# A change to a kernel

A Trainium2 kernel in Tile for eight cores. Each change is traced through the code before it is run; then its result is given, and at the end why.

## The inputs

From the reference program:

~~~python
kernel_name = 'mk_prb_d1_jaxref_r8_33caee'
~~~

The reference program's inputs, by name, type and shape, before any split over the cores:

~~~text
L0_attn_x: bfloat16 [1, 2048, 128]
L0_attn_Wq: bfloat16 [128, 128]
L0_attn_bq: bfloat16 [128]
L0_attn_Wk: bfloat16 [128, 128]
L0_attn_bk: bfloat16 [128]
L0_attn_Wv: bfloat16 [128, 128]
L0_attn_bv: bfloat16 [128]
L0_attn_Wo: bfloat16 [128, 128]
L0_attn_bo: bfloat16 [128]
L0_attn_U: bfloat16 [8, 8]
L0_attn_V: bfloat16 [8, 8]
L0_ffn_Wqkv: bfloat16 [6, 128, 3072]
L0_ffn_q_scale: bfloat16 [6, 64]
L0_ffn_k_scale: bfloat16 [6, 64]
L0_ffn_Wo: bfloat16 [6, 1024, 128]
L0_ffn_ln_g: bfloat16 [6, 128]
L0_ffn_ln_b: bfloat16 [6, 128]
L0_ffn_W1: bfloat16 [6, 128, 682]
L0_ffn_b1: bfloat16 [6, 682]
L0_ffn_W2: bfloat16 [6, 341, 128]
L0_ffn_b2: bfloat16 [6, 128]
~~~

## The kernel

This version passes the check below.

~~~python
import numpy as np
import ml_dtypes
from concourse import mybir
import concourse.bass as bass
F32 = mybir.dt.float32
BF = mybir.dt.bfloat16
I32 = mybir.dt.int32
AF = mybir.ActivationFunctionType
ALU = mybir.AluOpType
AX = mybir.AxisListType
PSUM = bass.MemoryType.PSUM
GRP = [list(range(8))]
NEG = -1.0e30
NL = 6
ORDER0 = ("bbbbvsvbsh" "aabbaabbahhvbbvaabbvhvaah"
          "BsaaBBsBBvsBaasBvsABsBpsAAsAAsAMAMAMA")
ORDER = ("bMbMbMbMvvbh" "aabbaabbEahEhvEbbvaaEbbEvhMMEaaMvh"
         "BEaaBBMEBBvEMBaaMBvMABEBpMXAAMMXAXAMXAMXMXAXAXA")
FORDER = "fffEEEEfff"
_SH = ("core_a", "core_b", "hbm")
def input_shard_spec():
    return {
        "L0_attn_Wq": (_SH, None),
        "L0_attn_bq": (_SH,),
        "L0_attn_Wk": (_SH, None),
        "L0_attn_bk": (_SH,),
        "L0_attn_Wv": (_SH, None),
    }
class _Pack:
    def __init__(self):
        self.n = 0
        self.parts = []
        self.loc = {}
    def add(self, name, arr):
        arr = np.asarray(arr, np.float32)
        full = np.zeros((128, arr.shape[1]), np.float32)
        full[: arr.shape[0]] = arr
        self.loc[name] = (self.n, arr.shape[1])
        self.parts.append(full)
        self.n += arr.shape[1]
    def array(self):
        return np.concatenate(self.parts, 1)
def _consts():
    b = _Pack()
    p = np.arange(128)
    b.add("ident", np.eye(128))
    q = p % 32
    kk = np.arange(64)
    ok = (kk[None] >= q[:, None]) & (kk[None] <= q[:, None] + 32)
    b.add("maskS", np.where(ok, 0.0, NEG))
    b.add("cmat", np.eye(128) - 1.0 / 128)
    b.add("ones", np.ones((128, 2)) / 128.0)
    b.add("bones", np.stack([p < 64, p >= 64], 1))
    R = np.zeros((8, 128))
    R[p % 8, p] = 1
    b.add("R", R)
    b.add("bmask", (p[:, None] // 8) == (np.arange(128)[None] // 8))
    bm2 = np.zeros((16, 4, 3, 8))
    for g in range(4):
        if g % 2 == 0:
            bm2[g * 4:g * 4 + 8, g] = 1
    b.add("bm2", bm2.reshape(16, -1))
    f = _Pack()
    half = np.arange(0, 64, 2.0)
    inv = 1.0 / 10000.0 ** (half / 64)
    base = (half + 25.6) / 89.6
    base = np.concatenate([base, base])
    inv = np.concatenate([inv, inv])
    sgn = np.where(np.arange(64) < 32, -1.0, 1.0)
    tb = np.zeros((128, 3, 4, 64))
    for t in range(3):
        pos = (p + 128 * t) if t < 2 else (p % 32 - 32)
        ang = pos[:, None] * inv[None]
        sc = base[None] ** (pos[:, None] / 16.0)
        tb[:, t, 0] = np.cos(ang) * sc * 8.0
        tb[:, t, 1] = np.cos(ang) / sc
        tb[:, t, 2] = sgn * np.sin(ang) * sc * 8.0
        tb[:, t, 3] = sgn * np.sin(ang) / sc
    f.add("tb", tb.reshape(128, -1))
    r = p % 32
    nm = np.zeros((128, 4))
    nm[:, 0] = np.where((r >= 17) & (r < 25), -1.0, 0.0)
    nm[:, 1] = np.where((r >= 9) & (r < 17), -1.0, 0.0)
    nm[:, 2] = (r == 0)
    f.add("nm", nm)
    cores = []
    for c in range(8):
        k = _Pack()
        okc = ok.copy()
        if c == 0:
            okc[:32, :32] = False
        k.add("maskS0", np.where(okc, 0.0, NEG))
        sx = np.zeros((128, 8, 128))
        if c > 0:
            sx[:, c - 1] = np.eye(128)
        k.add("selx", sx.reshape(128, -1))
        k.add("flag", np.full((128, 2), float(c > 0)))
        cores.append(k.array())
    return b, f, k.loc, np.stack(cores)
def kernel(tc, ins, outs):
    nc = tc.nc
    V, S, G, T = nc.vector, nc.scalar, nc.gpsimd, nc.tensor
    x = ins["L0_attn_x"][0]
    out = outs[0][0]
    bp, fp, kloc, karr = _consts()
    bt = nc.inline_tensor(bp.array().astype(ml_dtypes.bfloat16), name="cst_b")
    ft = nc.inline_tensor(fp.array().astype(np.float32), name="cst_f")
    idt = nc.inline_tensor(np.eye(128).astype(np.float32), name="cst_i")
    kt = nc.inline_tensor(karr.astype(ml_dtypes.bfloat16), name="cst_k")
    pid = nc.partition_id()
    prv = (pid + 7) % 8
    from contextlib import ExitStack
    with ExitStack() as es:
        es.enter_context(tc.manual_schedule(engines={mybir.EngineType.PE}))
        cp = es.enter_context(tc.tile_pool(name="cst", bufs=1))
        wp = es.enter_context(tc.tile_pool(name="wts", bufs=1))
        sp = es.enter_context(tc.tile_pool(name="work", bufs=2))
        sp1 = es.enter_context(tc.tile_pool(name="work1", bufs=1))
        ap_ = es.enter_context(tc.tile_pool(name="awork", bufs=2))
        pb = es.enter_context(tc.tile_pool(name="psb", bufs=4, space=PSUM))
        pa = es.enter_context(tc.tile_pool(name="psa", bufs=1, space=PSUM))
        def bank(nm):
            return pb.tile([128, 512], F32, name=nm, tag="b")
        def bankb(nm):
            return pb.tile([128, 1024], BF, name=nm, tag="b")
        cb = cp.tile([128, bp.n], BF, name="cb")
        cf = cp.tile([128, fp.n], F32, name="cf")
        ck = cp.tile([128, karr.shape[2]], BF, name="ck")
        xo = cp.tile([128, 2, 128], BF, name="xo")
        xh = cp.tile([64, 128], BF, name="xh")
        xo2 = cp.tile([128, 2, 128], BF, name="xo2")
        idf = cp.tile([128, 128], F32, name="idf")
        nc.sync.dma_start(out=xo[:], in_=x[bass.ds(pid * 256, 256), :].rearrange("(t p) c -> p t c", p=128))
        nc.sync.dma_start(out=xh[:], in_=x[bass.ds(prv * 256 + 192, 64), :])
        nc.scalar.dma_start(out=idf[:], in_=idt[:, :])
        nc.scalar.dma_start(out=cb[:], in_=bt[:, :])
        def C(n, rows=128):
            o, w = bp.loc[n]
            return cb[0:rows, o:o + w]
        def CF(n, rows=128):
            o, w = fp.loc[n]
            return cf[0:rows, o:o + w]
        def CK(n):
            o, w = kloc[n]
            return ck[:, o:o + w]
        ident, identf = C("ident"), idf[:]
        Wqkv = [wp.tile([128, 3072], BF, name=f"wqkv{l}", tag="wqkv", bufs=2) for l in range(NL)]
        Wo = [wp.tile([128, 8, 128], BF, name=f"wo{l}") for l in range(NL)]
        W1 = [wp.tile([128, 682], BF, name=f"w1{l}") for l in range(NL)]
        W2 = [wp.tile([128, 3, 128], BF, name=f"w2{l}") for l in range(NL)]
        cols = wp.tile([128, 12, NL], BF, name="cols")
        sct = wp.tile([128, NL, 2, 64], BF, name="sct")
        ZQ = [wp.tile([128, 2, 512], BF, name=f"ZQ{g}") for g in range(4)]
        zv = wp.tile([128, 16, 2, 128], BF, name="zv")
        G.memset(cols[:], 0.0)
        G.memset(zv[:], 0.0)
        G.memset(zv[:, :, 0, 8:9], 1.0)
        G.memset(zv[:, :, 1, 40:41], 1.0)
        for g in range(4):
            G.memset(ZQ[g][0:64, 1, :], 0.0)
            G.memset(ZQ[g][64:128, 0, :], 0.0)
        SZ = [128, 128, 85]
        def load_w(l):
            if l == 0:
                for c in (0, 1, 2):
                    nc.sync.dma_start(out=Wqkv[l][:, c * 1024:c * 1024 + 1024], in_=ins["L0_ffn_Wqkv"][l, :, c * 1024:c * 1024 + 1024])
            else:
                nc.sync.dma_start(out=Wqkv[l][:], in_=ins["L0_ffn_Wqkv"][l])
        def load_r(l):
            nc.sync.dma_start(out=Wo[l][:], in_=ins["L0_ffn_Wo"][l].rearrange("(c p) o -> p c o", p=128))
            nc.sync.dma_start(out=W1[l][:], in_=ins["L0_ffn_W1"][l])
            nc.sync.dma_start(out=W2[l][:, 0:2, :], in_=ins["L0_ffn_W2"][l, 0:256, :].rearrange("(c p) o -> p c o", p=128))
            nc.sync.dma_start(out=W2[l][0:85, 2, :], in_=ins["L0_ffn_W2"][l, 256:341, :])
        def load_small():
            for j, n in ((0, "q"), (1, "k")):
                src = ins[f"L0_ffn_{n}_scale"][:, :].unsqueeze(0)
                nc.sync.dma_start(out=sct[:, :, j, :], in_=src.to_broadcast([128, NL, 64]))
        def load_cols():
            for i in range(2):
                for c in range(3):
                    o = 341 * i + 128 * c
                    nc.sync.dma_start(out=cols[0:SZ[c], 3 * i + c, :], in_=ins["L0_ffn_b1"][:, o:o + SZ[c]].rearrange("l p -> p l"))
            for i, n in enumerate(("ln_g", "ln_b", "b2")):
                nc.sync.dma_start(out=cols[:, 6 + i, :], in_=ins["L0_ffn_" + n].rearrange("l p -> p l"))
        wq = wp.tile([16, 3, 128], BF, name="wq")
        bqk = wp.tile([16, 2], BF, name="bqk")
        uv = wp.tile([8, 2, 8], BF, name="uv")
        wof = wp.tile([128, 128], BF, name="wof")
        bcol = wp.tile([128, 2], BF, name="bcol")
        def load_a():
            for i, n in enumerate(("Wq", "Wk", "Wv")):
                nc.scalar.dma_start(out=wq[:, i, :], in_=ins["L0_attn_" + n][:, :])
            nc.scalar.dma_start(out=bqk[:, 0:1], in_=ins["L0_attn_bq"][:].unsqueeze(1))
            nc.scalar.dma_start(out=bqk[:, 1:2], in_=ins["L0_attn_bk"][:].unsqueeze(1))
            nc.scalar.dma_start(out=uv[:, 0, :], in_=ins["L0_attn_U"][:, :])
            nc.scalar.dma_start(out=uv[:, 1, :], in_=ins["L0_attn_V"][:, :])
        def load_a2():
            nc.sync.dma_start(out=wof[:], in_=ins["L0_attn_Wo"][:, :])
            nc.sync.dma_start(out=bcol[:, 0:1], in_=ins["L0_attn_bv"][:].unsqueeze(1))
            nc.sync.dma_start(out=bcol[:, 1:2], in_=ins["L0_attn_bo"][:].unsqueeze(1))
        load_w(0)
        nc.sync.dma_start(out=cf[:], in_=ft[:, :])
        nc.sync.dma_start(out=ck[:], in_=kt[bass.ds(pid, 1)].rearrange("o p f -> (o p) f"))
        load_small()
        load_a()
        load_r(0)
        load_w(1)
        load_cols()
        load_a2()
        for l in range(1, NL):
            load_r(l)
        for l in range(2, NL):
            load_w(l)
        nc.sync.dma_start(out=xo2[:], in_=x[bass.ds(pid * 256, 256), :].rearrange("(p t) c -> p t c", t=2))
        def rsqrt(dst, s, np_, n, nm, tg="", E=None):
            E = E or V
            y = sp.tile([128, n], F32, name=f"rsy{nm}", tag=f"rsy{n}{tg}")
            t = sp.tile([128, n], F32, name=f"rst{nm}", tag=f"rst{n}{tg}")
            E.tensor_scalar(y[0:np_].bitcast(I32), s.bitcast(I32), -0.5, float(0x5F3759DF), op0=ALU.mult, op1=ALU.add)
            if E is G:
                for i in range(2):
                    G.tensor_tensor(t[0:np_], y[0:np_], y[0:np_], op=ALU.mult)
                    G.tensor_tensor(t[0:np_], t[0:np_], s, op=ALU.mult)
                    G.tensor_scalar(t[0:np_], t[0:np_], -0.5, 1.5, op0=ALU.mult, op1=ALU.add)
                    G.tensor_tensor(dst if i == 1 else y[0:np_], t[0:np_], y[0:np_], op=ALU.mult)
                return
            for i in range(2):
                E.scalar_tensor_tensor(t[0:np_], y[0:np_], -0.5, y[0:np_], op0=ALU.mult, op1=ALU.mult)
                E.tensor_tensor(t[0:np_], t[0:np_], s, op=ALU.mult)
                E.scalar_tensor_tensor(dst if i == 1 else y[0:np_], t[0:np_], 1.5, y[0:np_], op0=ALU.add, op1=ALU.mult)
        def ln_tok(src, np_, n, dst, nm):
            mv = sp.tile([128, n, 2], F32, name=f"mv{nm}", tag=f"mv{nm}")
            st = sp.tile([128, n, 6], F32, name=f"st{nm}", tag=f"st{nm}")
            for i in range(n):
                V.bn_stats(st[0:np_, i, :], src[0:np_, i, :])
                V.bn_aggr(mv[0:np_, i, :], st[0:np_, i, :])
            ve = sp.tile([128, n], F32, name=f"ve{nm}", tag=f"ve{nm}")
            rs = sp.tile([128, n], F32, name=f"rr{nm}", tag=f"rr{nm}")
            V.tensor_scalar(ve[0:np_], mv[0:np_, :, 1], 1e-5, None, op0=ALU.add)
            rsqrt(rs[0:np_], ve[0:np_], np_, n, nm, nm, V)
            for i in range(n):
                V.tensor_scalar(dst[0:np_, i, :], src[0:np_, i, :], mv[0:np_, i, 0:1], rs[0:np_, i:i + 1], op0=ALU.subtract, op1=ALU.mult)
        wmt = cp.tile([128, 512], BF, name="wmt")
        V.memset(wmt[:], 1.0)
        def warm(n, after=None):
            with ExitStack() as ws:
                ws.enter_context(tc.high_priority(-3000))
                wb = pa.tile([128, 512], F32, name="wb", tag="ax", bufs=3)
                for _ in range(n):
                    T.matmul(wb[:], wmt[:, 0:128], wmt[:], start=True, stop=True)
        warm(14)
        xno = cp.tile([128, 2, 128], F32, name="xno")
        ln_tok(xo, 128, 2, xno, "o")
        xhv = xh[:].unsqueeze(1)
        xnh = cp.tile([64, 1, 128], F32, name="xnh")
        ln_tok(xhv, 64, 1, xnh, "h")
        xT = sp.tile([128, 256], F32, name="xT0", tag="xT")
        p0 = bank("p0")
        for t in range(2):
            T.transpose(p0[:, t * 128:t * 128 + 128], xno[:, t, :], identf)
        warm(6, T.transpose(p0[:, 256:320], xnh[:, 0, :], idf[0:64, 0:64]).ins)
        V.tensor_copy(xT[:], p0[:, 0:256])
        flag = cp.tile([128, 1], F32, name="flagf")
        V.tensor_copy(flag[:], CK("flag")[:, 0:1])
        hx0 = sp.tile([128, 34], F32, name="hx0")
        V.tensor_scalar(hx0[:, 0:33], p0[:, 256 + 31:256 + 64], flag[:], None, op0=ALU.mult)
        xg = wp.tile([128, 8, 512], BF, name="xg")
        xs_ = cp.tile([128, 512], BF, name="xhl")
        V.tensor_copy(xs_[:, 0:256], p0[:, 0:256])
        V.tensor_tensor(xs_[:, 256:512], p0[:, 0:256], xs_[:, 0:256], op=ALU.subtract)
        with tc.collective(replica_groups=GRP, shared_outs=[xg[:]], sems=1) as cc:
            (recv,) = cc.sems
            cc.remote_dma_broadcast_einops(xg[:], xs_[:], remote_sem=recv, repeat="R p f -> S p R f")
            cc.wait_inc(recv, 16, acquire=[xg[:]])
        colf = cp.tile([128, 12, NL], F32, name="colf")
        b1f = cp.tile([128, 6, NL], F32, name="b1f")
        tabs = []
        for l in range(NL):
            tb = wp.tile([128, 3, 4, 64], BF, name=f"tb{l}")
            E = V if l == 0 else G
            tbc = CF("tb").rearrange("p (t j c) -> p t j c", t=3, j=4)
            E.tensor_tensor(tb[:, :, 0:2, :], tbc[:, :, 0:2, :], sct[:, l].unsqueeze(1).to_broadcast([128, 3, 2, 64]), op=ALU.mult)
            for i in range(2):
                E.tensor_tensor(tb[:, :, 2:4, 32 * i:32 * i + 32], tbc[:, :, 2:4, 32 * i:32 * i + 32],
                                sct[:, l, :, 32 - 32 * i:64 - 32 * i].unsqueeze(1).to_broadcast([128, 3, 2, 32]), op=ALU.mult)
            tabs.append(tb)
        def prep_b1():
            V.tensor_copy(colf[:], cols[:])
            V.tensor_copy(b1f[:], colf[:, 0:6, :])
            b1p = bank("b1p")
            for l in range(NL):
                for i in range(6):
                    off = 341 * (i // 3) + 128 * (i % 3)
                    n = SZ[i % 3]
                    T.matmul(b1p[0:n, l * 6 + i:l * 6 + i + 1], W1[l][:, off:off + n], cols[:, 7, l:l + 1], start=True, stop=True)
            for i in range(6):
                n = SZ[i % 3]
                pv_ = b1p[0:n, 0:36].rearrange("p (l i) -> p l i", l=NL)[:, :, i]
                V.tensor_tensor(b1f[0:n, i, :], pv_, colf[0:n, i, :], op=ALU.add)
        def exchange(mine, n, nm):
            return exchange_b(exchange_a(mine, n, nm), n, nm)
        def exchange_a(mine, n, nm):
            ev = sp.tile([128, 8, n], BF, name=f"ev{nm}", tag=f"ev{n}")
            with tc.collective(replica_groups=GRP, shared_outs=[ev[:]], sems=1) as cc:
                (recv,) = cc.sems
                cc.remote_dma_broadcast_einops(ev[:], mine[:], remote_sem=recv, repeat="R p f -> S p R f")
                cc.wait_inc(recv, 16, acquire=[ev[:]])
            return ev
        def exchange_b(ev, n, nm):
            hx = bank(f"hx{nm}")
            sx = CK("selx").rearrange("p (r c) -> p r c", r=8)
            for r in range(8):
                gate[nm[0]] = T.matmul(hx[:, 0:n], sx[:, r, :], ev[:, r, :], start=(r == 0), stop=(r == 7)).ins
            return hx
        def abank(nm):
            return pa.tile([128, 512], F32, name=nm, tag="ax", bufs=3)
        def amax(nm):
            return pa.tile([128, 512], F32, name=nm, tag="ax", bufs=3)
        wu = sp1.tile([128, 128], BF, name="wu")
        bvf = sp1.tile([128, 2], F32, name="bvf")
        YN = wp.tile([128, 16, 16], BF, name="YN")
        ZK = wp.tile([128, 2048], BF, name="ZK")
        BU = sp1.tile([128, 16, 8], BF, name="BU")
        BV = sp1.tile([128, 16, 8], BF, name="BV")
        def a_setup():
            pr = abank("prep")
            T.matmul(pr[:, 0:16], C("R", 8), uv[:].rearrange("p a b -> p (a b)"), start=True, stop=True)
            rep = sp1.tile([128, 2, 8], BF, name="rep")
            V.tensor_copy(rep[:], pr[:, 0:16].rearrange("p (a b) -> p a b", a=2))
            bm = C("bmask").rearrange("p (h r) -> p h r", h=16)
            V.tensor_tensor(BU[:], bm, rep[:, 0, :].unsqueeze(1).to_broadcast([128, 16, 8]), op=ALU.mult)
            V.tensor_tensor(BV[:], bm, rep[:, 1, :].unsqueeze(1).to_broadcast([128, 16, 8]), op=ALU.mult)
            BV2 = sp1.tile([16, 4, 32], BF, name="BV2")
            V.memset(BV2[:], 0.0)
            V.tensor_tensor(BV2[:, :, 1:25].rearrange("p g (i r) -> p g i r", i=3),
                            C("bm2", 16).rearrange("p (g i r) -> p g i r", g=4, i=3),
                            rep[0:16, 1, :].unsqueeze(1).unsqueeze(1).to_broadcast([16, 4, 3, 8]), op=ALU.mult)
            BV2f = BV2[:].rearrange("p g r -> p (g r)")
            yield
            pr2 = abank("prep2")
            T.matmul(pr2[:, 0:128], wq[:, 0, :], BV2f, start=True, stop=True)
            T.matmul(pr2[:, 128:256], wq[:, 1, :], BV2f, start=True, stop=True)
            T.matmul(pr2[:, 256:272], wq[:, 2, :], BV[0:16, 0:2, :].rearrange("p h r -> p (h r)"), start=True, stop=True)
            T.matmul(pr2[:, 280:281], BV2f, bqk[:, 0:1], start=True, stop=True)
            T.matmul(pr2[:, 281:282], BV2f, bqk[:, 1:2], start=True, stop=True)
            wz = sp1.tile([128, 2, 272], BF, name="wz")
            V.tensor_copy(wz[:, 0, :], pr2[:, 0:272])
            V.tensor_tensor(wz[:, 1, :], pr2[:, 0:272], wz[:, 0, :], op=ALU.subtract)
            zb = sp1.tile([128, 2], F32, name="zb")
            sq8 = float(1.0 / np.sqrt(np.float32(8.0)))
            V.tensor_scalar(zb[:, 0:1], pr2[:, 280:281], sq8, None, op0=ALU.mult)
            V.tensor_tensor(zb[:, 1:2], pr2[:, 281:282], CF("nm")[:, 2:3], op=ALU.add)
            yield
            for g in range(4):
                gs = slice(g * 512, g * 512 + 512)
                xhi_g = xg[:, 2 * g:2 * g + 2, 0:256]
                xlo_g = xg[:, 2 * g:2 * g + 2, 256:512]
                for qk in range(2):
                    pz = abank("pz")[:]
                    wsl = slice(qk * 128, qk * 128 + 128)
                    T.matmul(pz, wz[:, 0, wsl], xhi_g, start=True, stop=False)
                    T.matmul(pz, wz[:, 1, wsl], xhi_g, start=False, stop=False)
                    T.matmul(pz, wz[:, 0, wsl], xlo_g, start=False, stop=True)
                    zf = ap_.tile([128, 512], F32, name=f"zf{qk}{g}", tag="zf", bufs=1)
                    S.activation(zf[:], pz, AF.Identity, bias=zb[:, qk:qk + 1], scale=(sq8 if qk == 0 else 1.0))
                    zh = ap_.tile([128, 512], BF, name=f"zh{qk}{g}", tag="zh", bufs=1)
                    S.activation(zh[:], pz, AF.Identity, bias=zb[:, qk:qk + 1], scale=(sq8 if qk == 0 else 1.0))
                    if qk == 0:
                        for h in range(2):
                            r = slice(64 * h, 64 * h + 64)
                            V.scalar_tensor_tensor(ZQ[g][r, h, :], zh[r, :], CF("nm")[r, qk:qk + 1], zf[r, :], op0=ALU.mult, op1=ALU.add)
                    else:
                        V.scalar_tensor_tensor(ZK[:, gs], zh[:], CF("nm")[:, qk:qk + 1], zf[:], op0=ALU.mult, op1=ALU.add)
                yield
            pvz = abank("pvz")
            for t in range(16):
                T.matmul(pvz[:, t * 16:t * 16 + 16], xg[:, t // 2, (t % 2) * 128:(t % 2) * 128 + 128], wz[:, 0, 256:272], start=True, stop=True)
            for h in range(2):
                V.tensor_copy(zv[:, :, h, 32 * h:32 * h + 8], pvz[:, 0:256].rearrange("p (t h r) -> p t h r", t=16, h=2)[:, :, h])
            yield
        def a_oproj():
            pw1 = abank("pw1")
            pwt = pw1[:].bitcast(BF)
            T.transpose(pwt[:, 0:128], wof[:], ident)
            woT = sp1.tile([128, 128], BF, name="woT")
            V.tensor_copy(woT[:], pwt[:, 0:128])
            yield
            pw2 = abank("pw2")
            T.matmul(pw2[:, 0:128], BU[:].rearrange("p h r -> p (h r)"), woT[:], start=True, stop=True)
            T.matmul(pw2[:, 128:129], BV[:].rearrange("p h r -> p (h r)"), bcol[:, 0:1], start=True, stop=True)
            T.matmul(pw2[:, 129:130], ident, bcol[:, 1:2], start=True, stop=True)
            V.tensor_copy(wu[:], pw2[:, 0:128])
            V.tensor_copy(bvf[:, 0:1], pw2[:, 128:129])
            V.tensor_copy(bvf[:, 1:2], pw2[:, 129:130])
            yield
        nmbs = {}
        enext = [0]
        tail = [False]
        def a_pass1(qc):
            mp = ap_.tile([128, 2, 4, 4], F32, name=f"mp{qc}", tag="mp")
            for qt in range(4):
                for kc in range(4):
                    if tail[0]:
                        ps2 = [amax("ps0"), amax("ps1")]
                        for h in range(2):
                            r = slice(64 * h, 64 * h + 64)
                            T.matmul(ps2[h][:], ZQ[qc][r, h, qt * 128:qt * 128 + 128], ZK[r, kc * 512:kc * 512 + 512], start=True, stop=True)
                        for h in range(2):
                            V.tensor_reduce(mp[:, h, qt, kc:kc + 1], ps2[h][:], axis=AX.X, op=ALU.max)
                        yield
                        continue
                    for h in range(2):
                        ps = amax("ps")
                        T.matmul(ps[:], ZQ[qc][:, h, qt * 128:qt * 128 + 128], ZK[:, kc * 512:kc * 512 + 512], start=True, stop=True)
                        V.tensor_reduce(mp[:, h, qt, kc:kc + 1], ps[:], axis=AX.X, op=ALU.max)
                        yield
            nm_ = ap_.tile([128, 2, 4], F32, name=f"nm{qc}", tag="nm")
            V.tensor_reduce(nm_[:], mp[:], axis=AX.X, op=ALU.max, negate=True)
            nmb = ap_.tile([128, 8], BF, name=f"nmb{qc}", tag="nmb")
            V.tensor_copy(nmb[:], nm_[:].rearrange("p h q -> p (h q)"))
            nmbs[qc] = nmb
        def a_pass2(qc):
            nmb = nmbs[qc]
            pm = abank("pm")
            for h in range(2):
                for qt in range(4):
                    T.matmul(pm[64 * h:64 * h + 1, qt * 128:qt * 128 + 128], nmb[:, h * 4 + qt:h * 4 + qt + 1], ident, start=True, stop=True)
            for h in range(2):
                S.copy(ZQ[qc][64 * h:64 * h + 1, h, :], pm[64 * h:64 * h + 1, :])
            yield
            yield
            pv_ = pa.tile([128, 512], F32, name="pv", tag="av", bufs=1)
            prev = []
            def flush():
                kc, h, PA = prev.pop(0)
                T.matmul(pv_[:], zv[:, kc, h, :], PA[:], start=(kc == 0 and h == 0), stop=(kc == 15 and h == 1), skip_group_check=True)
            for kc in range(16):
                if tail[0]:
                    pes = [bank("pe0"), bank("pe1")]
                    PAs = [ap_.tile([128, 512], BF, name=f"PA{qc}{kc}{h}", tag="PA", bufs=6) for h in range(2)]
                    for h in range(2):
                        r = slice(64 * h, 64 * h + 64)
                        T.matmul(pes[h][:], ZK[r, kc * 128:kc * 128 + 128], ZQ[qc][r, h, :], start=True, stop=True)
                    for h in range(2):
                        S.activation(PAs[h][:], pes[h][:], AF.Exp)
                    while len(prev) > 2:
                        flush()
                    for h in range(2):
                        prev.append((kc, h, PAs[h]))
                    yield
                    continue
                for h in range(2):
                    if len(prev) == 3:
                        flush()
                    pe = abank("pe")
                    T.matmul(pe[:], ZK[:, kc * 128:kc * 128 + 128], ZQ[qc][:, h, :], start=True, stop=True)
                    PA = ap_.tile([128, 512], BF, name=f"PA{qc}{kc}{h}", tag="PA", bufs=6)
                    S.activation(PA[:], pe[:], AF.Exp)
                    prev.append((kc, h, PA))
                    yield
            while len(prev) > 1:
                flush()
            yield
            flush()
            ys = ap_.tile([64, 512], F32, name=f"ys{qc}", tag="ys")
            S.copy(ys[:], pv_[0:64, :])
            enext[0] = qc + 1
            yield
            pyt = abank("pyt")
            for qt in range(4):
                T.transpose(pyt[:, qt * 64:qt * 64 + 64], ys[:, qt * 128:qt * 128 + 128], idf[0:64, 0:64])
            pv4 = pyt[:, 0:256].rearrange("p (q h r) -> p q h r", q=4, h=2)
            rdy = ap_.tile([128, 4, 2], F32, name=f"rdy{qc}", tag="rdy")
            V.reciprocal(rdy[:], pv4[:, :, :, 8])
            V.tensor_tensor(YN[:, qc * 4:qc * 4 + 4, :].rearrange("p q (h r) -> p q h r", h=2), pv4[:, :, :, 0:8],
                            rdy[:].unsqueeze(3).to_broadcast([128, 4, 2, 8]), op=ALU.mult)
        done = {"s": 0, "M": 0}
        def s_all():
            yield from a_setup()
            done["s"] = 1
        def m_all():
            for qc in range(4):
                yield from a_pass1(qc)
                done["M"] = qc + 1
        def e_all():
            for qc in range(4):
                while done["M"] <= qc:
                    next(gens["M"], None)
                yield from a_pass2(qc)
        gens = {"s": s_all(), "M": m_all(), "E": e_all()}
        epos = [0]
        seg = []
        def pull(kd):
            if not done["s"]:
                kd = "s"
            elif kd == "s":
                kd = "M"
            elif kd in "EX" and done["M"] <= enext[0]:
                if kd == "E":
                    return
                kd = "M"
            if kd in "EX":
                kd = "E"
                epos[0] += 1
            next(gens[kd], None)
        gate = {}
        for l in range(NL):
            if l > 0:
                pay = sp.tile([128, 34], BF, name=f"pay{l}", tag="pay")
                V.tensor_copy(pay[:], xT[:, 222:256])
                eva = exchange_a(pay, 34, f"a{l}")
            xs = sp.tile([128, 288], BF, name=f"xs{l}", tag="xs")
            V.tensor_copy(xs[0:64, 160:288], xT[0:64, 128:256])
            S.copy(xs[64:128, 160:288], xT[64:128, 127:255])
            V.tensor_copy(xs[0:64, 32:160], xT[0:64, 0:128])
            S.copy(xs[64:128, 33:160], xT[64:128, 0:127])
            W = Wqkv[l]
            kT = sp.tile([128, 8, 288], BF, name=f"kT{l}", tag="kT", bufs=1)
            qT = sp.tile([128, 8, 256], BF, name=f"qT{l}", tag="qT", bufs=1)
            xn2 = sp.tile([128, 256], F32, name=f"x2{l}", tag="xT")
            VW = [sp.tile([128, 4, 512], BF, name=f"vw{l}{t}", tag=f"vw{t}") for t in range(2)]
            tb = tabs[l]
            Wv = W[:, 2048:3072].rearrange("p (i e f) -> p i e f", i=4, e=2)
            def vwin(t, w):
                pvw = bank("pvw")
                for par in range(2):
                    T.matmul(pvw[64 * par:64 * par + 64, :], xs[:, t * 128 + 32 * w:t * 128 + 32 * w + 64], Wv[:, :, par, :], start=True, stop=True)
                S.copy(VW[t][:, w, :], pvw[:])
            def vals():
                for t, w in ((1, 3), (1, 2), (1, 1), (1, 0), (0, 3), (0, 2), (0, 1), (0, 0)):
                    vwin(t, w)
                    yield
            def halo():
                if l == 0:
                    hx = hx0
                else:
                    hx = exchange_b(eva, 34, f"a{l}")[:, 1:34]
                S.copy(xs[0:64, 0:32], hx[0:64, 1:33])
                S.copy(xs[64:128, 0:33], hx[64:128, 0:33])
                yield
                ph = bank("ph")
                for c in range(8):
                    T.matmul(ph[:, c * 32:c * 32 + 32], W[:, 1024 + c * 128:1024 + c * 128 + 128], xs[:, 0:32], start=True, stop=True)
                sqh = sp.tile([128, 8, 32], BF, name=f"sqh{l}", tag="sqh")
                S.activation(sqh[:], ph[:, 0:256].rearrange("p (c k) -> p c k", c=8), AF.Square)
                yield
                ssh = bank("ssh")
                for c in range(8):
                    g, j = c // 2, c % 2
                    T.matmul(ssh[32 * g:32 * g + 32, 2 * j:2 * j + 2], sqh[:, c, :], C("bones"), start=True, stop=True)
                kvh = bank("kvh")
                for g in range(4):
                    T.matmul(kvh[32 * g:32 * g + 32, 0:256], xs[:, 0:32], W[:, 1024 + g * 256:1024 + g * 256 + 256], start=True, stop=True)
                ssv = sp.tile([128, 4], F32, name=f"ssv{l}", tag="ssv4")
                V.tensor_scalar(ssv[:], ssh[:, 0:4], 1e-24, None, op0=ALU.max)
                rsh = sp.tile([128, 4], F32, name=f"rsh{l}", tag="rsh")
                rsqrt(rsh[:], ssv[:], 128, 4, f"h{l}", E=G)
                khn = sp.tile([128, 4, 64], BF, name=f"khn{l}", tag="khn")
                V.tensor_tensor(khn[:], kvh[:, 0:256].rearrange("p (h c) -> p h c", h=4), rsh[:].unsqueeze(2).to_broadcast([128, 4, 64]), op=ALU.mult)
                yield
                khc = sp.tile([128, 4, 64], BF, name=f"khc{l}", tag="khc")
                khs = sp.tile([128, 4, 64], BF, name=f"khs{l}", tag="khs")
                G.tensor_tensor(khc[:], khn[:], tb[:, 2, 1, :].unsqueeze(1).to_broadcast([128, 4, 64]), op=ALU.mult)
                for i in range(2):
                    G.tensor_tensor(khs[:, :, 32 * i:32 * i + 32], khn[:, :, 32 - 32 * i:64 - 32 * i],
                                    tb[:, 2, 3, 32 * i:32 * i + 32].unsqueeze(1).to_broadcast([128, 4, 32]), op=ALU.mult)
                yield
                kth = bank("kth")
                for j in range(2):
                    T.matmul(kth[:, j * 128:j * 128 + 128], khc[:, 2 * j:2 * j + 2, :], ident, start=True, stop=False)
                    T.matmul(kth[:, j * 128:j * 128 + 128], khs[:, 2 * j:2 * j + 2, :], ident, start=False, stop=True)
                S.copy(kT[:, :, 0:32].rearrange("p (g j) k -> p j g k", j=2), kth[:, 0:256].rearrange("p (j g k) -> p j g k", j=2, g=4))
            def qk(t):
                xt = xs[:, 32 + t * 128:160 + t * 128]
                sq = sp.tile([128, 16, 128], BF, name=f"sq{l}{t}", tag="sq")
                for b4 in range(4):
                    pr = bank("pr")
                    for i in range(4):
                        c = b4 * 4 + i
                        gate["pr"] = T.matmul(pr[:, i * 128:i * 128 + 128], W[:, c * 128:c * 128 + 128], xt, start=True, stop=True).ins
                    S.activation(sq[:, b4 * 4:b4 * 4 + 4, :], pr[:].rearrange("p (c k) -> p c k", c=4), AF.Square)
                    yield
                ss = bank("ss")
                for c in range(16):
                    gate["ss"] = T.matmul(ss[:, 2 * c:2 * c + 2], sq[:, c, :], C("bones"), start=True, stop=True).ins
                ssv = sp.tile([128, 32], F32, name=f"sv{l}{t}", tag="ssv32")
                V.tensor_scalar(ssv[:], ss[:, 0:32], 1e-24, None, op0=ALU.max)
                rs = sp.tile([128, 32], F32, name=f"rs{l}{t}", tag="rs32")
                rsqrt(rs[:], ssv[:], 128, 32, f"{l}{t}")
                yield
                qn = sp.tile([128, 32, 64], BF, name=f"qn{l}{t}", tag="qn")
                qc = sp.tile([128, 32, 64], BF, name=f"qc{l}{t}", tag="qc")
                qs = sp.tile([128, 32, 64], BF, name=f"qs{l}{t}", tag="qs")
                def rope(j):
                    hs = slice(16 * j, 16 * j + 16)
                    for b4 in (2 * j, 2 * j + 1):
                        pq = bank("pq")
                        T.matmul(pq[:], xt, W[:, b4 * 512:b4 * 512 + 512], start=True, stop=True)
                        V.tensor_tensor(qn[:, b4 * 8:b4 * 8 + 8, :], pq[:].rearrange("p (h c) -> p h c", h=8),
                                        rs[:, b4 * 8:b4 * 8 + 8].unsqueeze(2).to_broadcast([128, 8, 64]), op=ALU.mult)
                        if b4 % 2 == 0:
                            yield
                    V.tensor_tensor(qc[:, hs, :], qn[:, hs, :], tb[:, t, j, :].unsqueeze(1).to_broadcast([128, 16, 64]), op=ALU.mult)
                    for i in range(2):
                        (G if j == 0 else V).tensor_tensor(qs[:, hs, 32 * i:32 * i + 32], qn[:, hs, 32 - 32 * i:64 - 32 * i],
                                        tb[:, t, 2 + j, 32 * i:32 * i + 32].unsqueeze(1).to_broadcast([128, 16, 32]), op=ALU.mult)
                    yield
                def flip(j):
                    for b4 in (2 * j, 2 * j + 1):
                        pt = bank("pt")
                        for i in range(4):
                            c = b4 * 4 + i
                            T.matmul(pt[:, i * 128:i * 128 + 128], qc[:, 2 * c:2 * c + 2, :], ident, start=True, stop=False)
                            T.matmul(pt[:, i * 128:i * 128 + 128], qs[:, 2 * c:2 * c + 2, :], ident, start=False, stop=True)
                        src = pt[:].rearrange("p (c k) -> p c k", c=4)
                        if b4 < 2:
                            S.copy(qT[:, b4 * 4:b4 * 4 + 4, t * 128:t * 128 + 128], src)
                        else:
                            S.copy(kT[:, b4 * 4 - 8:b4 * 4 - 4, 32 + t * 128:160 + t * 128], src)
                        yield
                if t == 1:
                    yield from rope(0)
                    yield from rope(1)
                    yield from flip(0)
                    yield from flip(1)
                else:
                    yield from rope(1)
                    yield from flip(1)
                    yield from rope(0)
                    yield from flip(0)
            OT = sp.tile([128, 8, 256], BF, name=f"OT{l}", tag="OT", bufs=1)
            def att(t):
                Sp = [bank("S0"), bank("S1")]
                mS = CK("maskS0") if t == 0 else C("maskS")
                for par in range(2):
                    T.matmul(Sp[par][:], ident, mS.unsqueeze(1).to_broadcast([128, 8, 64]), start=True, stop=False, skip_group_check=True)
                for j in range(8):
                    for w in range(4):
                        for par in range(2):
                            r = slice(par * 64, par * 64 + 64)
                            a0 = t * 128 + 32 * w
                            gate["s"] = T.matmul(Sp[par][32 * w:32 * w + 32, j * 64:j * 64 + 64], qT[r, j, a0:a0 + 32], kT[r, j, a0:a0 + 64],
                                     start=False, stop=False, skip_group_check=True).ins
                ng = sp.tile([128, 2, 8], BF, name=f"ng{l}{t}", tag="ng")
                for par in range(2):
                    V.tensor_reduce(ng[:, par, :], Sp[par][:].rearrange("p (j k) -> p j k", j=8), axis=AX.X, op=ALU.max, negate=True)
                yield
                P = sp.tile([128, 2, 8, 64], BF, name=f"P{l}{t}", tag="P")
                PT = sp.tile([128, 2, 4, 128], BF, name=f"PT{l}{t}", tag="PT")
                for par in range(2):
                    T.matmul(Sp[par][:], ident, ng[:, par, :].unsqueeze(2).to_broadcast([128, 8, 64]), start=False, stop=True, skip_group_check=True)
                    S.activation(P[:, par], Sp[par][:].rearrange("p (j k) -> p j k", j=8), AF.Exp)
                    yield
                pp = bankb("pp")
                for par in range(2):
                    for i in range(4):
                        T.transpose(pp[:, par * 512 + i * 128:par * 512 + i * 128 + 128], P[:, par, 2 * i:2 * i + 2, :].rearrange("p e k -> p (e k)"), ident)
                    src = pp[:, par * 512:par * 512 + 512].rearrange("p (i q) -> p i q", i=4)
                    S.copy(PT[:, par], src)
                    yield
                On = sp.tile([128, 16, 64], BF, name=f"On{l}{t}", tag="On")
                rD = sp.tile([128, 16], F32, name=f"rD{l}{t}", tag="rD")
                pd = bank("pd")
                pdv = pd[:, 0:16].rearrange("p (i e a) -> p i e a", i=4, e=2)
                for par in range(2):
                    for i in range(4):
                        T.matmul(pdv[:, i, :, par], PT[:, par, i, :], C("bones"), start=True, stop=True)
                V.reciprocal(rD[:], pd[:, 0:16])
                po = [bank("po0"), bank("po1")]
                for par in range(2):
                    for i in range(4):
                        for w in range(4):
                            for e in range(2):
                                r = slice(e * 64, e * 64 + 64)
                                T.matmul(po[e][w * 32:w * 32 + 32, (2 * i + par) * 64:(2 * i + par) * 64 + 64], PT[r, par, i, w * 32:w * 32 + 32],
                                         VW[t][r, w, (2 * i + par) * 64:(2 * i + par) * 64 + 64], start=True, stop=True)
                yield
                pot = bankb("pot")
                OTv = OT[:].rearrange("p (i e) q -> p e i q", e=2)
                for e in range(2):
                    V.tensor_tensor(On[:].rearrange("p (i e a) c -> p e i a c", e=2, a=2)[:, e], po[e][:].rearrange("p (i a c) -> p i a c", i=4, a=2),
                                    rD[:].rearrange("p (i e a) -> p e i a", e=2, a=2)[:, e].unsqueeze(3).to_broadcast([128, 4, 2, 64]), op=ALU.mult)
                    for i in range(4):
                        h = 4 * i + 2 * e
                        T.transpose(pot[:, e * 512 + i * 128:e * 512 + i * 128 + 128], On[:, h:h + 2, :].rearrange("p a c -> p (a c)"), ident)
                    S.copy(OTv[:, e, :, t * 128:t * 128 + 128], pot[:, e * 512:e * 512 + 512].rearrange("p (i q) -> p i q", i=4))
                    yield
                py = bank("py")
                for ci, c in enumerate((0, 2, 4, 6, 1, 3, 5, 7)):
                    T.matmul(py[:, 0:128], Wo[l][:, c, :], OT[:, c, t * 128:t * 128 + 128], start=(ci == 0), stop=(ci == 7))
                gate["v"] = V.tensor_tensor(xn2[:, t * 128:t * 128 + 128], py[:, 0:128], xT[:, t * 128:t * 128 + 128], op=ALU.add).ins
                yield
            def run(order, g):
                for ch in order:
                    if ch in "EMXs":
                        pull(ch)
                    else:
                        next(g[ch], None)
            xn3 = sp.tile([128, 256], F32, name=f"x3{l}", tag="xT")
            def ffn():
                pay2 = sp.tile([128, 2], BF, name=f"payb{l}", tag="payb")
                V.tensor_copy(pay2[:], xn2[:, 254:256])
                evb = exchange_a(pay2, 2, f"b{l}")
                yield
                xf = sp.tile([128, 256], BF, name=f"xf{l}", tag="xf")
                V.tensor_copy(xf[0:64, :], xn2[0:64, :])
                V.tensor_copy(xf[64:128, 1:256], xn2[64:128, 0:255])
                yield
                hx2 = exchange_b(evb, 2, f"b{l}")
                V.tensor_copy(xf[64:128, 0:1], hx2[64:128, 1:2])
                pdd = bank("pdd")
                warm(1, T.matmul(pdd[:, 0:256], C("cmat"), xf[:], start=True, stop=True).ins)
                dq = sp.tile([128, 256], BF, name=f"dq{l}", tag="dq")
                S.activation(dq[:], pdd[:, 0:256], AF.Square)
                ds = sp.tile([128, 256], BF, name=f"ds{l}", tag="ds")
                S.copy(ds[:], pdd[:, 0:256])
                yield
                pvr = bank("pvr")
                for t in range(2):
                    wi = T.matmul(pvr[:, t:t + 1], dq[:, t * 128:t * 128 + 128], C("ones")[:, 0:1], start=True, stop=True).ins
                warm(1, wi)
                vv = sp.tile([128, 2], F32, name=f"vv{l}", tag="vv")
                V.tensor_scalar(vv[:], pvr[:, 0:2], 1e-5, None, op0=ALU.add)
                rr = sp.tile([128, 2], F32, name=f"rrf{l}", tag="rrf")
                rsqrt(rr[:], vv[:], 128, 2, f"f{l}")
                yield
                prb = bank("prb")
                for t in range(2):
                    mi = T.matmul(prb[:, t * 128:t * 128 + 128], rr[:, t:t + 1].to_broadcast([128, 128]), identf, start=True, stop=True).ins
                xnf = sp.tile([128, 256], BF, name=f"xnf{l}", tag="xnf")
                V.scalar_tensor_tensor(xnf[:], ds[:], colf[:, 6, l:l + 1], prb[:, 0:256], op0=ALU.mult, op1=ALU.mult)
                yield
                us = []
                pz = []
                for i in range(3):
                    n = SZ[i]
                    pz_ = bank("pz")
                    T.matmul(pz_[0:n, 0:256], W1[l][:, 341 + 128 * i:341 + 128 * i + n], xnf[:], start=True, stop=True)
                    wi = T.matmul(pz_[0:n, 256:512], W1[l][:, 128 * i:128 * i + n], xnf[:], start=True, stop=True).ins
                    ge = sp.tile([128, 256], BF, name=f"ge{l}{i}", tag=f"ge{i}")
                    S.activation(ge[0:n, :], pz_[0:n, 0:256], AF.Gelu, bias=b1f[0:n, 3 + i, l:l + 1])
                    u = sp.tile([128, 256], BF, name=f"u{l}{i}", tag=f"u{i}")
                    V.scalar_tensor_tensor(u[0:n, :], pz_[0:n, 256:512], b1f[0:n, i, l:l + 1], ge[0:n, :], op0=ALU.add, op1=ALU.mult)
                    us.append(u)
                yield
                warm(2, wi)
                dm = sp.tile([1, 2], F32, name=f"dm{l}", tag="dm")
                S.activation(dm[:, 0:1], ge[0:1, 0:1], AF.Exp, scale=0.0)
                pw = bank("pw")
                for i in range(3):
                    n = SZ[i]
                    mi = T.matmul(pw[:, 0:256], W2[l][0:n, i, :], us[i][0:n, :], start=(i == 0), stop=(i == 2))
                V.scalar_tensor_tensor(xn3[:], pw[:, 0:256], colf[:, 8, l:l + 1], xn2[:], op0=ALU.add, op1=ALU.add)
                yield
            gf = ffn()
            run(ORDER0 if l == 0 else ORDER, dict(a=qk(0), b=qk(1), h=halo(), v=vals(), A=att(0), B=att(1), p=gf))
            if l == 0:
                prep_b1()
            if l == 1:
                for _ in a_oproj():
                    pass
            run(FORDER, dict(p=gf, f=gf))
            for _ in gf:
                pass
            xT = xn3
        fin = sp1.tile([128, 256], F32, name="fin")
        V.tensor_scalar(fin[:], xT[:], bvf[:, 1:2], None, op0=ALU.add)
        pt2 = bank("pt2")
        for t in range(2):
            T.transpose(pt2[:, t * 128:t * 128 + 128], fin[:].rearrange("c (p t) -> c t p", t=2)[:, t], identf)
        base = sp1.tile([128, 256], F32, name="base")
        V.tensor_tensor(base[:], pt2[:, 0:256], xo2[:].rearrange("p t c -> p (t c)"), op=ALU.add)
        tail[0] = True
        for i in range(140):
            pull("E")
            pull("M")
        for _ in gens["E"]:
            pass
        YR = wp.tile([128, 8, 32], BF, name="YR")
        from concourse.kernels.custom_comms.mesh import tile_mesh_alltoall_device
        tile_mesh_alltoall_device(tc, YR[:], YN[:].rearrange("p (s t) c -> p s (t c)", s=8), replica_groups=GRP)
        yT = sp1.tile([128, 256], BF, name="yT")
        for t in range(2):
            yc = sp1.tile([128, 8, 16], BF, name=f"yc{t}")
            V.tensor_copy(yc[:], YR[:, :, t * 16:t * 16 + 16])
            pyb = bankb("pyb")
            T.transpose(pyb[:, 0:128], yc[:].rearrange("p r c -> p (r c)"), ident)
            S.activation(yT[:, t * 128:t * 128 + 128], pyb[:, 0:128], AF.Identity, bias=bvf[:, 0:1])
        pf = bank("pf")
        for t in range(2):
            T.matmul(pf[:, t * 128:t * 128 + 128], yT[:].rearrange("c (p t) -> c t p", t=2)[:, t], wu[:], start=True, stop=True)
        fo = sp1.tile([128, 256], BF, name="fo")
        V.tensor_tensor(fo[:], pf[:, 0:256], base[:], op=ALU.add)
        ev = sp1.tile([128, 8, 256], BF, name="evf")
        with tc.collective(replica_groups=GRP, shared_outs=[ev[:]], sems=1) as cc:
            (recv,) = cc.sems
            cc.remote_dma_broadcast_einops(ev[:], fo[:], remote_sem=recv, repeat="R p f -> S p R f")
            cc.wait_inc(recv, 16, acquire=[ev[:]])
        nc.sync.dma_start(out=out[:, :].rearrange("(r p t) c -> p r (t c)", r=8, t=2), in_=ev[:])
~~~

## The check

Each version is built for the chip and then run in the instruction-level simulator with its race detector on. The run must end, and the outputs must be finite and agree with the reference within bounds. A version can fail by a data race, a semaphore race, a deadlock, NaN or inf, wrong values, a read of memory that it has not written, or a refusal by the build. The simulator fills memory that was never written with NaN and refuses most reads of bytes that still belong to an earlier tile. Tile gives a tile its slot at its first write; tiles of one tag take their slots in the order in which the code first writes them, while other ready work may be reordered; a deadlock over slots is found when the kernel is built.

## Change 1, to the kernel above

~~~diff
--- before.py
+++ after.py
@@ -14,9 +14,9 @@
 NL = 6
 ORDER0 = ("bbbbvsvbsh" "aabbaabbahhvbbvaabbvhvaah"
           "BsaaBBsBBvsBaasBvsABsBpsAAsAAsAMAMAMA")
-ORDER = ("bMbMbMbMvvbh" "aabbaabbEahEhvEbbvaaEbbEvhMMEaaMvh"
-         "BEaaBBMEBBvEMBaaMBvMABEBpMXAAMMXAXAMXAMXMXAXAXA")
-FORDER = "fffEEEEfff"
+ORDER = ("bMbMbMbMvvbh" "aabbaabbahEhvEbbvaabbEvhMMaaMvh"
+         "BEaaBBEBBvMBaaMBvMABBpMXAAMMXAXAMXAXAXA")
+FORDER = "ffEfEEEEEfff"
 _SH = ("core_a", "core_b", "hbm")
 def input_shard_spec():
     return {
~~~

### Trace

1. Hunk, first part: `ORDER` (layers 1 to 5) loses several `E` and `M` letters. Second part: `FORDER` goes from `fffEEEEfff` to `ffEfEEEEEfff`. `ORDER0` keeps its text. No tile, shape, tag, semaphore or operand is edited. The letters decide where `pull` advances generators `s`, `M` and `E`, so the touched tags include "ax" (bufs=3), "av" (bufs=1), "b" (bufs=4), "PA", "mp", "nmb".

2. Question: does every layer generator still receive enough steps? Per-layer letters in new ORDER: first piece `bMbMbMbMvvbh` has b 5, v 2, h 1.
 - Yields of `qk`: 4 (b4 loop) + 1 (after ss) + rope 2 each + flip 2 each = 13, so 13 steps consume all yields; the last flip copy precedes yield 13.
 - b in the second piece `aabbaabbahEhvEbbvaabbEvhMMaaMvh`: bb, bb, bb, bb = 8. Total 13.
 - a: aa, aa, a, aa, aa = 9 here; third piece `BEaaBBEBBvMBaaMBvMABBpMXAAMMXAXAMXAXAXA` has aa, aa = 4. Total 13.

3. h: 1 + `h`,`h`,`h`,`h` in the second piece (ahEh gives 2, Evh 1, Mvh 1) = 5. `halo` has four yields (after copies, sqh, khn, khs), then the fifth step makes kth and its copy into `kT[:, :, 0:32]`. Complete.
 v: first piece 2; second piece hv, bbv, Ev, Mv = 4; third piece Bv, Bv = 2. Total 8, equal to the eight windows.

4. B: `att` yields are 1 (ng), 2 (P), 2 (PT), 1 (po), 2 (OT), 1 (end) = 9. New third piece: B, BB, BB, B, B, then `ABB` 2 = 9. A: `A` before BB, AA, A, A, A, A, A = `A`,`AA`(3),`XA`(4),`XA`(5),`MXA`... Counting the tail `MXAAMMXAXAMXAXAXA`: AA 2, A, A, A, A, A = 7, plus 1 = 8.

5. Recount of step 4's tail: M X A A M M X A X A M X A X A X A. The As: A, A, then XA, XA, then XA, XA, XA = 7. With the earlier A: 8, one short of nine if `att` needs nine.
 Old tail `MXAAMMXXAXAMXAMXMXAXAXA`: AA, A, A, A, A, A, A: X A A | M M X X A | X A | M X A | M X M X A | X A | X A = 2+6 = 8, plus `MABEB` 1 = 9.

6. What is the ninth A? Steps run: 1 to ng; 2 and 3 give P; 4 and 5 give PT; 6 gives po; 7 and 8 give the OT halves; 9 runs the `py` matmuls and the `xn2[:, 0:128]` write. So the count must be at least nine. The string again: `BEaaBBEBBvMBaaMBvMABBpMXAAMMXAXAMXAXAXA`. After p: M, X, A, A, M, M, X, A, X, A, M, X, A, X, A, X, A. Seven As after p, one before: eight. The ninth step never runs in `run(ORDER...)`.

7. Is att(0) finished elsewhere? `run(FORDER, dict(p=gf, f=gf))` holds no A, and `for _ in gf` drains only ffn. The dict is a temporary, so att(0) is dropped. For layers 1 to 5, `py` for t=0 and its add into `xn2[:, 0:128]` are never emitted.

8. Who else writes `xn2[:, 0:128]`? `xn2 = sp.tile(..., tag="xT")` is written only by att(0) and att(1). att(1) writes columns 128 to 255. In layer 1, ffn then reads `xn2[0:64, :]` into `xf` and `xn2[:]` into `xn3`: columns 0 to 127 were not written under this tile. Tag xT has two slots, so the bytes belong to an earlier xT tile or are unwritten for this tile; the simulator refuses such a read.

9. Layer 0's ORDER0 remains complete, so the first faulty read is at layer 1. Does the build stop earlier? The p letter runs `pay2` from columns 254:256, which att(1)'s nine B steps have written; that closes. Tile may also object at trace time to reading an unwritten region, but the printed lines do not show it.

10. The attention work: E pulls dropped are recovered by the tail of 140 pulls each of E and M, then `for _ in gens["E"]`. In FORDER, `f` letters are 6 in number: f,f,f,f,f,f = old 6 (`fff`+`fff`); new `ff`,`f`,`fff` = 6, and the drain covers the rest. `exchange_b` reads `evb` after its wait. E runs over "ax" tiles that are short-lived within one step except pv in "av"; `pull` still guards E with `done["M"] <= enext[0]`. While `warm` shares "ax", each holder is read by its own step. No deadlock is visible there.

11. Weighing: the missing ninth A step leaves half of `xn2` unwritten in layers 1 to 5 on every schedule. The slot earlier held another tile (xT0 or a later xT), so a stale or unwritten read is met first; NaN or wrong values would only follow if it were let through. The forecast is a read of bytes not written under this tile.

Verdict before the run: it reads memory that it has not written, or goes out of bounds (chance of passing: 6 in 100).

### Result

The version read memory that it had not written, or went out of bounds.

~~~text
concourse.bass_interp.WorkerFailure: Worker process crashed during simulation: 1 (exit code 1), 2 (exit code 1), 3 (exit code 1), 4 (exit code 1), 5 (exit code 1), 6 (exit code 1), 7 (exit code 1), 8 (exit code 1)
Worker 1 raised RuntimeError: Attempt to read data for sbuf tensor x21_1334 (id: 168) accessed memory that's potentially conflicting with
- x20_360 (line 520, id: 86)
(The other workers' errors are in this exception's `raised`, and on stderr.)
~~~

## Trying a fix

Steps 6 to 8 found it: `x21` is layer 1's `xn2`, whose columns 0 to 127 the missing ninth `A` should write. Tag `xT` has two slots, rotating xT0, `x20`, x30, `x21`, so those bytes still belong to layer 0's `x20`. One `A` in `ORDER` restores the write.

~~~diff
--- before.py
+++ after.py
@@ -16,5 +16,5 @@
           "BsaaBBsBBvsBaasBvsABsBpsAAsAAsAMAMAMA")
 ORDER = ("bMbMbMbMvvbh" "aabbaabbahEhvEbbvaabbEvhMMaaMvh"
-         "BEaaBBEBBvMBaaMBvMABBpMXAAMMXAXAMXAXAXA")
+         "BEaaBBEBBvMBaaMBvMABBpMXAAMMXAXAMXAXAXAA")
 FORDER = "ffEfEEEEEfff"
 _SH = ("core_a", "core_b", "hbm")
~~~

The string now gives `att(0)` nine steps, so `py` and its add fill `xn2[:, 0:128]` before `ffn` reads them in all of layers 1 to 5. The other counts hold: a 13, b 13, h 5, v 8, B 9, and seven ffn steps. The two adjacent `A` steps hold `po1`, `pot` and `py`, within the four slots of tag "b". The thinned pulls leave work that the tail drains. The remaining risk is a hidden slot or ordering fault in the moved E and M work. Chance of passing: 92 in 100.

The patched version passed the check.

The run confirms that nine As write columns 0 to 127 of `xn2` before they are read, and that the moved letters of `FORDER` and the thinned pulls pass with it; each of them was not tested alone. The patch cures the fault and adds no order. It gives up only the dropped `A`: the other dropped letters stay out. The printed code shows no second place to mend. The patched version was not run on a chip.

## Why change 1 failed

The rule comes from the code: `att` is a generator, and whatever follows a `yield` is emitted only if another letter asks for it. Before the change nine As in `ORDER` matched the ninth step, which adds into `xn2`. On a chip (not run) the instruction would be absent as well: half the tokens would carry a stale residual and wrong values would follow, by the code.

The trace in hindsight. The cause is the real one. Step 6 decided it, by matching the eight As to the nine steps that `att` needs; steps 7 and 8 carried it to the unwritten columns of `xn2`. Step 5 misquotes the old tail: the printed string has `MMXAXA`, not `MMXXAXA`. The extra X changes no count of As: the tail holds eight, as the step says, so the total of nine stands. Step 1 is incomplete: `ORDER` also loses two Xs and the decisive A, and the tag that this A touches, "xT", is missing from its list.

Step 8 left open whether the bytes were an earlier tile's or never written; the message shows that an earlier tile still held them. Step 9 left open a refusal at trace time on unprinted builder behaviour; the run reached the simulator, so none came. Step 9 called `ORDER0` complete without a count; it holds nine As. Step 10 is wrong that each holder of an "ax" slot is read by its own step: nothing reads the `wb` tile of `warm`. It saw no deadlock, and none came: the build, which would find a deadlock over slots, went through, and the patched version passes with the same `FORDER`.

To carry over. When a change edits a string that steps generators, count each letter against the steps that its generator needs (its yields, and one more where code follows the last yield), and check which generators are drained afterwards: where nothing drains it, a generator one letter short loses its last step and every write in it.
